# Cross-attention with residual and layer norms, then a routed feed-forward

A Trainium2 kernel in raw Bass, and a series of changes to it. Each change is traced through the code, then its result is given.

The kernel walks 32 sequences of 100 tokens in groups of four, with each engine running its own `step(g, b)` and n = g * GB + b. Matrix products run on tensor as three products of high and low halves; scalar writes the high halves, the exponentials and their sums, vector writes most of the low halves, the masking, the softmax peaks and reciprocals and the normalising, and gpsimd writes `rstd`, `kbd.lo`, most of `cT.lo` and the scaling of the probabilities. Scores and attention outputs share the PSUM tensor `A`, the chunk products and turned probabilities share two banks `Bk`, and turned rows pass through `C`. Counting semaphores order everything: each producer raises one per row, chunk or use, and each consumer waits for the count it needs. A second phase routes tokens to experts and runs the feed-forward passes.

## The inputs

The reference program's inputs, by name, type and shape:

~~~text
x: float32 [32, 100, 512]
ctx_1024: float32 [32, 722, 512]
L0_xattn_WQ: float32 [512, 512]
L0_xattn_WK: float32 [512, 512]
L0_xattn_WV: float32 [512, 512]
L0_xattn_Wfc: float32 [512, 512]
L0_xattn_bfc: float32 [512]
L0_ffn_gate_w: float32 [16, 512]
L0_ffn_Wg: float32 [16, 1024, 512]
L0_ffn_Wu: float32 [16, 1024, 512]
L0_ffn_Wd: float32 [16, 512, 1024]
L0_ffn_Ws_g: float32 [1024, 512]
L0_ffn_Ws_u: float32 [1024, 512]
L0_ffn_Ws_d: float32 [512, 1024]
~~~

## The kernel

This version passes the check below. Parts that the changes do not touch are left out, as marked.

~~~python
from contextlib import ExitStack
import numpy as np
import concourse.bass as bass
from concourse import mybir
P = 128
B, SQ, D = 32, 100, 512
NH = 16
DK = D // NH
KC = D // P
HC = P // DK
TOK = B * SQ
GB = 4
GT = GB * SQ
NG = B // GB
E = 16
F = 1024
FC = F // P
CAP = SQ * 2 // E
SLOTS = B * CAP
XT_N = SLOTS // P
CT = CAP // XT_N
TT = B * E // P
N0 = 512
SH = 1 + (TOK - N0) // SLOTS
EPS = 1e-5
NEG = -1e30
# ... lines 27 to 30 left out
ALU = mybir.AluOpType
ACT = mybir.ActivationFunctionType
AX = mybir.AxisListType
ds = bass.ds
def ge(eng, sem, value):
    if not isinstance(value, int) or value > 0:
        eng.wait_ge(sem, value)
def ge_apart(eng, passed, sem, value):
    ge(eng, sem, value)
    if not isinstance(value, int):
        eng.sem_inc(passed, 1)
class Halves:
    def __init__(self, ctx, nc, name, shape):
        self.hi = ctx.enter_context(nc.sbuf_tensor(name + "_hi", shape, f32r))
        self.lo = ctx.enter_context(nc.sbuf_tensor(name + "_lo", shape, f32r))
def product(nc, out, lhs, rhs, li, ri, first, last):
    nc.tensor.matmul(out, lhs.hi[li], rhs.hi[ri], start=first, stop=False)
    nc.tensor.matmul(out, lhs.hi[li], rhs.lo[ri], start=False, stop=False)
    return nc.tensor.matmul(out, lhs.lo[li], rhs.hi[ri], start=False, stop=last)
def low_part(eng, lo, whole, hi):
    return eng.tensor_tensor(lo, whole, hi.bitcast(f32), ALU.subtract)
def attention(nc, t, logits):
    ctx = ExitStack()
    with ctx:
        def sb(name, shape, dt=f32):
            return ctx.enter_context(nc.sbuf_tensor(name, shape, dt))
        def sem(name):
            return ctx.enter_context(nc.semaphore(name))
# ... lines 59 to 89 left out
        A = ctx.enter_context(nc.psum_tensor("psA", [P, KC, 512], f32))
        Bk = [ctx.enter_context(nc.psum_tensor(f"psB{i}", [P, 512], f32)) for i in range(2)]
        C = ctx.enter_context(nc.psum_tensor("psC", [P, 512], f32))
        Dk = ctx.enter_context(nc.psum_tensor("psD", [P, 512], f32))
        WS = 2 * len("kqvo")
        WB = 3
# ... lines 96 to 124 left out
        def stage(j):
            third = probs[:, :, :].rearrange("p i n -> p (i n)")[:, ds(j % WB * 2 * D, 2 * D)]
            return third.rearrange("p (k n) -> p k n", k=2)
        def part(m, j):
            return m[:, 2 * (j % 2):2 * (j % 2) + 2, :]
        def has(n):
            return not isinstance(n, int) or 0 <= n < B
        def has_next(g, b):
            return b == GB - 1 and not (isinstance(g, int) and g >= NG - 1)
        def uses_before(g, b):
            return 2 * KC * (min(g + 1, NG) if isinstance(g, int) else g + 1) + KC * (GB * g + b - 1)
        def uses_p(g, b, c):
            return uses_before(g, b) + (c + 2 if c >= 2 and has_next(g, b) else c) + 1
        def uses_kq(g, i):
            return uses_before(g, GB - 1) + (2, 3, 6, 7, 8, 9, 10, 11)[i] + 1
        def uses_kq_of(g, i):
            return i + 1 if isinstance(g, int) and g == 0 else uses_kq(g - 1, i)
        HH = NH // 2
# ... lines 143 to 156 left out
        def _(sp):
            def load_x(m, slot):
                sp.dma_start(xin[:, slot, :], t.x[ds(m * SQ, SQ), :]).then_inc(x_in[slot], 16)
            def load_w(j):
                src = t.w["kqvo"[j // 2]].rearrange("(k p) n -> p k n", p=P)
                sp.dma_start(stage(j), part(src, j)).then_inc(w_in[j % WB], 16)
            def load_ctx(g):
                sp.dma_start(craw[:, :, :], t.ctxT.rearrange("(k p) n -> p k n", p=P)
                             [:, :, ds(g * GT, GT)]).then_inc(ctx_in, 16)
# ... lines 166 to 171 left out
            for j in range(2, WS):
                ge(sp, w_lo, j - WB + 1)
                load_w(j)
                if j == WB:
                    sp.wait_ge(xn_done, 1)
                    load_x(4, 0)
            sp.dma_start(mask[:, :], t.mask).then_inc(consts_in, 16)
# ... lines 179 to 182 left out
            for m in range(5, 8):
                sp.wait_ge(xn_done, m - 3)
                load_x(m, m % GB)
            def step(g, b):
                n = g * GB + b
                if b == 3 and not (isinstance(g, int) and g >= NG - 2):
                    sp.wait_ge(ctx_lo, n + 5)
                    load_ctx(g + 2)
                if has(n + 8) and not (isinstance(g, int) and g >= NG - 2):
                    ge(sp, xn_done, n + 5)
                    load_x(n + 8, b)
                if has(n - 2):
                    sp.wait_ge(x2_done, n - 1)
                    sp.dma_start(t.x2[ds((n - 2) * SQ, SQ), :], x2[:, b % 2, :]).then_inc(x2_out[b % 2], 16)
                    sp.wait_ge(xn2_done, n - 1)
                    sp.dma_start(t.xn2[ds((n - 2) * SQ, SQ), :], xn2[:, :]).then_inc(xn2_out, 16)
                if has(n - 1):
                    ge(sp, x2_done, n - 1)
                    sp.dma_start(xres[:, :], t.x[ds((n - 1) * SQ, SQ), :]).then_inc(xres_in, 16)
                if b == 2 and has(n - 6):
                    sp.wait_ge(x2T_lo, n - 2)
                    for side, dst in ((x2T.hi, t.x2T_hi), (x2T.lo, t.x2T_lo)):
                        sp.dma_start(dst[:, :, ds((g - 1) * GT, GT)], side[:, :, :].bitcast(f32)).then_inc(x2T_out, 16)
            groups(sp, step)
            for i in range(2):
                sp.wait_ge(x2_out[i], 16 * B // 2)
            sp.wait_ge(xn2_out, 16 * B)
            sp.wait_ge(x2T_out, 32 * NG)
        @block.gpsimd
        def _(pool):
# ... lines 213 to 215 left out
            pool.affine_select(out=ident[:, :], in_=ident[:, :], compare_op=ALU.not_equal, fill=1.0,
                               base=0, pattern=[[-1, P]], channel_multiplier=1).then_inc(setup, 1)
            def rstd(mv, slot, stat, eps_done, done, count):
                ge_apart(pool, pool_passed, stat, count)
                var = mv[:, slot, 1:2]
                pool.tensor_scalar(var, var, EPS, None, ALU.add).then_inc(eps_done, 1)
                pool.wait_ge(eps_done, count)
                pool.tensor_tensor(var, var, half[:, :], ALU.pow).then_inc(done, 1)
            def ctx_split(m, b):
                pool.wait_ge(ctx_hi, m + 1)
                s = slice(b * SQ, (b + 1) * SQ)
                low_part(nc.gpsimd, cT.lo[:, :, s], craw[:, :, s], cT.hi[:, :, s]).then_inc(ctx_lo, 1)
            def kbd_split(n, b):
                ge(pool, S_full, n)
                pool.tensor_tensor(kbd.lo[:, :, :].rearrange("p c (j k) -> p c j k", j=HC),
                                   kT.lo[:, :, b * SQ:(b + 1) * SQ].bitcast(f32).unsqueeze(2)
                                   .broadcast_to([P, KC, HC, SQ]),
                                   own[:, :].unsqueeze(1).unsqueeze(3).broadcast_to([P, KC, HC, SQ]),
                                   ALU.mult).then_inc(kbd_lo, 1)
            rstd(mv1, 0, ln1_mv, ln1_eps, ln1_rstd, 1)
            pool.memset(kbd.hi[:, :, :].bitcast(f32), 0.0).then_inc(setup, 1)
            pool.memset(own[:, :], 0.0).then_inc(setup, 1)
            pool.wait_ge(setup, 5)
            pool.affine_select(out=own[:, :], in_=own[:, :], compare_op=ALU.is_ge, fill=1.0, base=-DK,
                               pattern=[[-DK, HC]], channel_multiplier=1).then_inc(setup, 1)
            pool.wait_ge(setup, 6)
            pool.affine_select(out=own[:, :], in_=own[:, :], compare_op=ALU.is_ge, fill=0.0, base=0,
                               pattern=[[-DK, HC]], channel_multiplier=1).then_inc(setup, 1)
            for b in range(GB):
                if b < 2:
                    ctx_split(b, b)
                rstd(mv1, (b + 1) % 2, ln1_mv, ln1_eps, ln1_rstd, b + 2)
            pool.wait_ge(setup, 7)
            pool.wait_ge(B_dve, KC)
            kbd_split(0, 0)
            def normalise(n, b, half):
                heads = slice(half * HH, (half + 1) * HH)
                scores = probs[0:SQ, b % 2, :].rearrange("p (h k) -> p h k", h=NH)[:, heads, :]
                pool.wait_ge(inverted, 2 * n + half + 1)
                pool.tensor_tensor(scores, scores, total[:, b % 2, heads].unsqueeze(2).broadcast_to([SQ, HH, SQ]),
                                   ALU.mult).then_inc(normed, 1)
            def step(g, b):
                n = g * GB + b
                if has(n + 4) and b == 3:
                    ctx_split(n + 4, b)
                if has(n - 2):
                    if isinstance(g, int) and g == 0 and b == 2:
                        pool.wait_ge(consts_in, 32)
                    pool.wait_ge(xres_in, 16 * (n - 1))
                    xr = xres[:, :]
                    pool.tensor_tensor(xr, xr, bias[:, :], ALU.add).then_inc(biased, 1)
                if has(n) and b < GB - 1:
                    kbd_split(n + 1, b + 1)
                if has_next(g, b):
                    pool.wait_ge(B_dve, uses_kq(g, KC - 1))
                    kbd_split(n + 1, 0)
                if has(n):
                    normalise(n, b, 0)
                if has(n - 2):
                    rstd(mv2, b % 2, ln2_mv, ln2_eps, ln2_rstd, n - 1)
                if has(n + 5):
                    rstd(mv1, (b + 1) % 2, ln1_mv, ln1_eps, ln1_rstd, n + 6)
                if has(n + 4) and b < 3:
                    ctx_split(n + 4, b)
                if has(n):
                    normalise(n, b, 1)
            groups(pool, step)
        @block.scalar
        def _(act):
            def copy(out, in_):
                return nc.scalar.activation(out, in_, ACT.Copy)
            def w_split(j):
                act.wait_ge(w_in[j % WB], 16 * (j // WB + 1))
                copy(part(w["kqvo"[j // 2]].hi, j), stage(j)).then_inc(w_hi, 1)
            def xT_split(m, b):
                act.wait_ge(xt_full, m + 1)
                copy(xT.hi[:, :, b * SQ:(b + 1) * SQ], C[:, 0:KC * SQ].rearrange("p (k n) -> p k n", k=KC))\
                    .then_inc(xT_hi, 1)
            def ctx_split(m, b, g):
                if b == 0:
                    act.wait_ge(ctx_in, 16 * (g + 1))
                s = slice(b * SQ, (b + 1) * SQ)
                copy(cT.hi[:, :, s], craw[:, :, s]).then_inc(ctx_hi, 1)
            def kbd_split(n, b):
                for j in range(HC):
                    q = slice(DK * j, DK * (j + 1))
                    last = copy(kbd.hi[q, :, j * SQ:(j + 1) * SQ], kT.hi[q, :, b * SQ:(b + 1) * SQ].bitcast(f32))
                last.then_inc(kbd_hi, 1)
# ... lines 304 to 311 left out
            act.wait_ge(setup, 5)
            def kq_hi(i, use):
                act.wait_ge(B_full, use)
                copy((kT if i < KC else qT).hi[:, i % KC, :], Bk[i % 2][:, 0:GT]).then_inc(B_act, 1)
            def v_split(b, n):
                act.wait_ge(V_full, n + 1)
                ge(act, PV_full, n - 1)
                copy(v[b % 2].hi[:, :], Dk[0:SQ, :]).then_inc(v_hi, 1)
# ... lines 320 to 325 left out
            def exponentials(n, b, c):
                if c % 2 == 0:
                    act.wait_ge(shift_done, 2 * n + c // 2 + 1)
                for h in range(c * HC, (c + 1) * HC):
                    scores = probs[0:SQ, b % 2, h * SQ:(h + 1) * SQ]
                    last = nc.scalar.activation(scores, scores, ACT.Exp, bias=peak[:, b % 2, h:h + 1], scale=DK ** -0.5,
                                                accum_out=total[:, b % 2, h:h + 1])
                if c % 2:
                    last.then_inc(exped, 1)
            def p_hi(g, b, c):
                act.wait_ge(B_full, uses_p(g, b, c))
                copy(pT.hi[:, c, :], Bk[c % 2][0:SQ, 0:HC * SQ]).then_inc(B_act, 1)
            def x2T_split(g, b, n):
                act.wait_ge(x2t_full, n - 2)
                o = (b + 1) % GB
                if o == 0 and not (isinstance(g, int) and g == 0):
                    ge(act, x2T_out, 32 * g)
                copy(x2T.hi[:, :, o * SQ:(o + 1) * SQ],
                     C[:, 0:KC * SQ].rearrange("p (k n) -> p k n", k=KC)).then_inc(x2T_hi, 1)
            def logits_turned_in(g):
                act.wait_ge(LG_full, g)
                copy(lgT[:, :], C[0:E, 0:GT]).then_inc(lgT_done, 1)
            def logits_out(g):
                act.wait_ge(LGt_full, g)
                copy(logits[:, ds((g - 1) * GB * E, GB * E)], C[0:SQ, 0:GB * E]).then_inc(lg_done, 1)
            def step(g, b):
                n = g * GB + b
                if has(n + 4) and b == 3:
                    ctx_split(n + 4, b, g + 1)
                if has(n) and b < GB - 1:
                    act.wait_ge(S_full, n + 1)
                    kbd_split(n + 1, b + 1)
                if has(n - 1):
                    ge(act, PV_full, n - 1)
                    for c in (0, 1):
                        p_hi(g, b, c)
                if has(n - 7) and b == 3:
                    logits_turned_in(g)
                if not has_next(g, b) and has(n - 1):
                    for c in (2, 3):
                        p_hi(g, b, c)
                if has(n):
                    exponentials(n, b, 0)
                if has_next(g, b):
                    for i in (0, 1):
                        kq_hi(i, uses_kq(g, i))
                if has(n - 7) and b == 3:
                    logits_out(g)
                if has(n + 4) and b == 3:
                    xT_split(n + 4, b)
                if has_next(g, b):
                    for c in (2, 3):
                        p_hi(g, b, c)
                    exponentials(n, b, 1)
                    for i in (2, 3):
                        kq_hi(i, uses_kq(g, i))
                    act.wait_ge(B_act, uses_kq(g, KC - 1))
                    kbd_split(n + 1, 0)
                if has(n + 4) and b < 3:
                    xT_split(n + 4, b)
                if has(n - 1):
                    act.wait_ge(PV_full, n)
                    ge(act, O_full, n - 1)
                    for j in range(HC):
                        q = slice(DK * j, DK * (j + 1))
                        copy(yT.hi[q, :, :], A[q, :, j * SQ:(j + 1) * SQ]).then_inc(y_hi, 1)
                if not has_next(g, b) and has(n):
                    exponentials(n, b, 1)
                if has_next(g, b):
# ... lines 395 to 400 left out
                if has(n + 1):
                    v_split(b + 1, n + 1)
                if has_next(g, b):
                    for i in (6, 7):
                        kq_hi(i, uses_kq(g, i))
                if has(n - 3) and b < 3:
                    x2T_split(g, b, n)
# ... lines 408 to 415 left out
        @block.vector
        def _(dve):
            def w_split(j):
                dve.wait_ge(w_hi, j + 1)
                low_part(nc.vector, part(w["kqvo"[j // 2]].lo, j), stage(j), part(w["kqvo"[j // 2]].hi, j)).then_inc(w_lo, 1)
            def ln1_first(m, slot, g_loads):
                dve.wait_ge(x_in[slot], 16 * g_loads)
                nc.vector.bn_stats(stats1[:, 0, :], xin[:, slot, :]).then_inc(ln1_stats, 1)
                ge(dve, xn_done, m - 1)
                ge_apart(dve, dve_passed, ln1_stats, m + 1)
                nc.vector.bn_aggr(mv1[:, slot % 2, :], stats1[:, 0, :]).then_inc(ln1_mv, 1)
            def ln1_second(m, slot):
                dve.wait_ge(ln1_rstd, m + 1)
                ge(dve, xt_full, m)
                nc.vector.tensor_scalar(xn[:, :], xin[:, slot, :], mv1[:, slot % 2, 0:1],
                                        mv1[:, slot % 2, 1:2], ALU.subtract, ALU.mult).then_inc(xn_done, 1)
            def xT_split(m, b):
                dve.wait_ge(xT_hi, m + 1)
                s = slice(b * SQ, (b + 1) * SQ)
                low_part(nc.vector, xT.lo[:, :, s], C[:, 0:KC * SQ].rearrange("p (k n) -> p k n", k=KC),
                         xT.hi[:, :, s]).then_inc(xT_lo, 1)
            ln1_first(0, 0, 1)
            ln1_second(0, 0)
            for b in (2, 3):
                dve.wait_ge(ctx_hi, b + 1)
                s = slice(b * SQ, (b + 1) * SQ)
                low_part(nc.vector, cT.lo[:, :, s], craw[:, :, s], cT.hi[:, :, s]).then_inc(ctx_lo, 1)
            for b in range(GB):
                w_split(2 * b)
                ln1_first(b + 1, (b + 1) % GB, 1 + (b + 1) // GB)
                w_split(2 * b + 1)
                xT_split(b, b)
                ln1_second(b + 1, (b + 1) % GB)
            dve.wait_ge(gate_hi, 1)
            low_part(nc.vector, gate.lo[:, :, :], gate_raw[:, :, :], gate.hi[:, :, :]).then_inc(gate_lo, 1)
            dve.wait_ge(consts_in, 32)
            def kq_lo(i, use):
                side = kT if i < KC else qT
                dve.wait_ge(B_act, use)
                low_part(nc.vector, side.lo[:, i % KC, :], Bk[i % 2][:, 0:GT], side.hi[:, i % KC, :]).then_inc(B_dve, 1)
            def v_split(b, n):
                dve.wait_ge(v_hi, n + 1)
                low_part(nc.vector, v[b % 2].lo[:, :], Dk[0:SQ, :], v[b % 2].hi[:, :]).then_inc(v_lo, 1)
# ... lines 459 to 461 left out
            def halves(n, b, half):
                heads = slice(half * HH, (half + 1) * HH)
                scores = probs[0:SQ, b % 2, :].rearrange("p (h k) -> p h k", h=NH)[:, heads, :]
                return scores, peak[:, b % 2, heads]
            def masks(g, n, b, half):
                scores, _ = halves(n, b, half)
                chunks = slice(half * KC // 2, (half + 1) * KC // 2)
                if half == 0:
                    dve.wait_ge(S_full, n + 1)
                    if not (isinstance(g, int) and g == 0 and b < 2):
                        dve.wait_ge(B_full, uses_p(g, b - 1, 3) if b else uses_p(g - 1, 3, 3))
                nc.vector.tensor_tensor(
                    scores.rearrange("p (c j) k -> p c j k", j=HC),
                    A[0:SQ, chunks, 0:HC * SQ].rearrange("p c (j k) -> p c j k", j=HC),
                    mask[:, :].unsqueeze(1).unsqueeze(1).broadcast_to([SQ, KC // 2, HC, SQ]),
                    ALU.add).then_inc(masked, 1)
            def peaks(n, b, half):
                scores, top = halves(n, b, half)
                dve.wait_ge(masked, 2 * n + half + 1)
                nc.vector.tensor_reduce(top, scores, AX.X, ALU.max).then_inc(peaked, 1)
                dve.wait_ge(peaked, 2 * n + half + 1)
                nc.vector.tensor_scalar(top, top, -DK ** -0.5, None, ALU.mult).then_inc(shift_done, 1)
            def invert(n, b, half):
                heads = slice(half * HH, (half + 1) * HH)
                dve.wait_ge(exped, 2 * n + half + 1)
                nc.vector.reciprocal(total[:, b % 2, heads], total[:, b % 2, heads]).then_inc(inverted, 1)
            def p_lo(g, b, c):
                dve.wait_ge(B_act, uses_p(g, b, c))
                low_part(nc.vector, pT.lo[:, c, :], Bk[c % 2][0:SQ, 0:HC * SQ], pT.hi[:, c, :]).then_inc(B_dve, 1)
            def x2T_split(b, n):
                dve.wait_ge(x2T_hi, n - 2)
                o = (b + 1) % GB
                low_part(nc.vector, x2T.lo[:, :, o * SQ:(o + 1) * SQ],
                         C[:, 0:KC * SQ].rearrange("p (k n) -> p k n", k=KC),
                         x2T.hi[:, :, o * SQ:(o + 1) * SQ]).then_inc(x2T_lo, 1)
            def residual(g, b, n):
                dve.wait_ge(O_full, n - 1)
                dve.wait_ge(biased, n - 1)
                stored = g * 2 + b // 2 - 1
                ge(dve, x2_out[b % 2], 16 * stored)
                nc.vector.tensor_tensor(x2[:, b % 2, :], Dk[0:SQ, :], xres[:, :], ALU.add).then_inc(x2_done, 1)
            def p_los(g, b, cs):
                for c in cs:
                    p_lo(g, b, c)
            def kq_los(g, chunks):
                for i in chunks:
                    kq_lo(i, uses_kq(g, i))
            def step(g, b):
                n = g * GB + b
                nxt = has_next(g, b)
                if has(n):
                    masks(g, n, b, 0)
                if has(n - 1):
                    p_los(g, b, (0, 1))
                if has(n):
                    masks(g, n, b, 1)
                    peaks(n, b, 0)
                if not nxt and has(n - 1):
                    p_los(g, b, (2, 3))
                if not nxt and has(n - 2):
                    residual(g, b, n)
                if has(n):
                    peaks(n, b, 1)
                if nxt:
                    kq_los(g, (0, 1))
                    xT_split(n + 4, b)
                    p_los(g, b, (2, 3))
                if nxt and has(n - 2):
                    residual(g, b, n)
                if nxt:
                    kq_los(g, (2, 3))
                if has(n + 4) and not nxt:
                    xT_split(n + 4, b)
                if nxt:
                    invert(n, b, 0)
                if has(n - 1):
                    for j in range(HC):
                        dve.wait_ge(y_hi, HC * (n - 1) + j + 1)
                        q = slice(DK * j, DK * (j + 1))
                        last = low_part(nc.vector, yT.lo[q, :, :], A[q, :, j * SQ:(j + 1) * SQ], yT.hi[q, :, :])
                    last.then_inc(y_lo, 1)
                if has(n - 2):
                    dve.wait_ge(x2_done, n - 1)
                    nc.vector.bn_stats(stats2[:, 0, :], x2[:, b % 2, :]).then_inc(ln2_stats, 1)
                    ge_apart(dve, dve_passed, ln2_stats, n - 1)
                    nc.vector.bn_aggr(mv2[:, b % 2, :], stats2[:, 0, :]).then_inc(ln2_mv, 1)
                if has(n) and not nxt:
                    invert(n, b, 0)
                if has(n + 5):
                    ln1_first(n + 5, (b + 1) % GB, g + 2 + (b + 1) // GB)
                if nxt:
                    kq_los(g, (4, 5))
                if has(n - 3) and b == 3:
                    x2T_split(b, n)
                if has(n + 1):
                    v_split(b + 1, n + 1)
                if has(n + 5):
                    ln1_second(n + 5, (b + 1) % GB)
                if nxt:
                    kq_los(g, (6, 7))
                if has(n - 2):
                    dve.wait_ge(ln2_rstd, n - 1)
                    ge(dve, x2t_full, n - 2)
                    ge(dve, xn2_out, 16 * (n - 2))
                    nc.vector.tensor_scalar(xn2[:, :], x2[:, b % 2, :], mv2[:, b % 2, 0:1],
                                            mv2[:, b % 2, 1:2], ALU.subtract, ALU.mult).then_inc(xn2_done, 1)
                if has(n - 3) and b < 3:
                    x2T_split(b, n)
                if has(n):
                    invert(n, b, 1)
            groups(dve, step)
        @block.tensor
        def _(pe):
            def turn(src, dst_full):
                for k in range(KC):
                    last = nc.tensor.transpose(C[:, k * SQ:(k + 1) * SQ], src[:, k * P:(k + 1) * P], ident[0:SQ, 0:SQ])
                last.then_inc(dst_full, 1)
            pe.wait_ge(setup, 3)
            for b in range(GB):
                pe.wait_ge(xn_done, b + 1)
                ge(pe, xT_lo, b)
                turn(xn, xt_full)
            def kq(i, use):
                if not isinstance(use, int) or use > 2:
                    pe.wait_ge(B_dve, use - 2)
                weights, moving = (w["k"], cT) if i < KC else (w["q"], xT)
                for k in range(KC):
                    last = product(nc, Bk[i % 2][:, 0:GT], weights, moving,
                                   (slice(None), k, slice((i % KC) * P, (i % KC + 1) * P)),
                                   (slice(None), k, slice(None)), k == 0, k == KC - 1)
                last.then_inc(B_full, 1)
            def values(b):
                tokens = slice(b % GB * SQ, (b % GB + 1) * SQ)
                for k in range(KC):
                    last = product(nc, Dk[0:SQ, :], cT, w["v"], (slice(None), k, tokens),
                                   (slice(None), k, slice(None)), k == 0, k == KC - 1)
                last.then_inc(V_full, 1)
# ... lines 599 to 607 left out
            values(0)
            def p_turn(g, b, n, c):
                if c % 2 == 0:
                    pe.wait_ge(normed, 2 * (n - 1) + c // 2 + 1)
                pe.wait_ge(B_dve, uses_p(g, b, c) - 2)
                for j in range(HC):
                    h = c * HC + j
                    last = nc.tensor.transpose(Bk[c % 2][0:SQ, j * SQ:(j + 1) * SQ],
                                               probs[0:SQ, (b + 1) % 2, h * SQ:(h + 1) * SQ], ident[0:SQ, 0:SQ])
                last.then_inc(B_full, 1)
            def x2_turn(g, b, n):
                pe.wait_ge(xn2_done, n - 2)
                if has(n + 4):
                    pe.wait_ge(xT_lo, n + 5)
                else:
                    ge(pe, x2T_lo, n - 3)
                    ge(pe, lg_done, g if b == 3 else g - 1)
                turn(xn2, x2t_full)
            def router(g, n):
                pe.wait_ge(x2T_lo, GB * g)
                if not isinstance(g, int) or g == 1:
                    pe.wait_ge(gate_lo, 1)
                for k in range(KC):
                    last = product(nc, C[0:E, 0:GT], gate, x2T, (slice(None), k, slice(None)),
                                   (slice(None), k, slice(None)), k == 0, k == KC - 1)
                last.then_inc(LG_full, 1)
            def router_turn(g):
                ge_apart(pe, pe_passed, lgT_done, g)
                for i in range(GB):
                    last = nc.tensor.transpose(C[0:SQ, i * E:(i + 1) * E], lgT[:, i * SQ:(i + 1) * SQ],
                                               ident[0:E, 0:E])
                last.then_inc(LGt_full, 1)
            def x_turn(g, b, n):
                pe.wait_ge(xn_done, n + 5)
                ge(pe, x2T_lo, n - 3)
                if b == 3:
                    ge(pe, lg_done, g)
                turn(xn, xt_full)
            def project(g, b, n):
                if isinstance(g, int) and g == 0 and b == 2:
                    pe.wait_ge(w_lo, 8)
                pe.wait_ge(y_lo, n - 1)
                if has(n):
                    pe.wait_ge(v_lo, n + 1)
                else:
                    pe.wait_ge(x2_done, n - 2)
                for c in range(KC):
                    last = product(nc, Dk[0:SQ, :], yT, w["o"], (slice(None), c, slice(None)),
                                   (slice(None), c, slice(None)), c == 0, c == KC - 1)
                last.then_inc(O_full, 1)
            def step(g, b):
                n = g * GB + b
                first_group = isinstance(g, int) and g == 0
                if has(n):
                    pe.wait_ge(kbd_hi, n + 1)
                    pe.wait_ge(kbd_lo, n + 1)
                    if b == 0:
                        pe.wait_ge(B_dve, uses_kq_of(g, 2 * KC - 1))
                    if first_group and b == 1:
                        pe.wait_ge(masked, 2)
                    ge(pe, y_lo, n - 1)
                    for c in range(KC):
                        last = product(nc, A[0:SQ, c, 0:HC * SQ], qT, kbd, (slice(None), c, slice(b * SQ, (b + 1) * SQ)),
                                       (slice(None), c, slice(None)), True, True)
                    last.then_inc(S_full, 1)
                if has(n - 1):
                    for c in (0, 1):
                        p_turn(g, b, n, c)
                if has(n - 7) and b == 3:
                    router(g, n)
                if has_next(g, b):
                    pe.wait_ge(ctx_lo, n + 5)
                    for i in (0, 1):
                        kq(i, uses_kq(g, i))
                if has(n - 7) and b == 3:
                    router_turn(g)
                if has_next(g, b):
                    x_turn(g, b, n)
                    p_turn(g, b, n, 2)
                if has(n - 2):
                    project(g, b, n)
                if has(n - 1) and not has_next(g, b):
                    p_turn(g, b, n, 2)
                if has(n - 1):
                    p_turn(g, b, n, 3)
                if has_next(g, b):
                    for i in (2, 3):
                        kq(i, uses_kq(g, i))
                if has(n + 4) and not has_next(g, b):
                    x_turn(g, b, n)
                if has(n - 1):
                    if has(n):
                        pe.wait_ge(masked, 2 * n + 2)
                    else:
                        pe.wait_ge(y_lo, n - 1)
                    for c in range(KC):
                        pe.wait_ge(B_dve, uses_p(g, b, c))
                        last = product(nc, A[:, c, 0:HC * SQ], v[(b + 1) % 2], pT,
                                       (slice(None), slice(c * P, (c + 1) * P)),
                                       (slice(None), c, slice(None)), True, True)
                    last.then_inc(PV_full, 1)
                if has_next(g, b):
                    pe.wait_ge(xT_lo, n + 5)
                    for i in (4, 5):
                        kq(i, uses_kq(g, i))
                if has(n - 3) and b == 3:
                    x2_turn(g, b, n)
                if has(n + 1):
# ... lines 716 to 718 left out
                    values(b + 1)
                if has_next(g, b):
                    for i in (6, 7):
                        kq(i, uses_kq(g, i))
                if has(n - 3) and b < 3:
                    x2_turn(g, b, n)
# ... lines 725 to 728 left out
def feed_forward(nc, t, logits):
    ctx = ExitStack()
    with ctx:
        def sb(name, shape, dt=f32):
            return ctx.enter_context(nc.sbuf_tensor(name, shape, dt))
        def sem(name):
            return ctx.enter_context(nc.semaphore(name))
        RG, RD = 4, 4
# ... lines 737 to 759 left out
        G = [ctx.enter_context(nc.psum_tensor(f"psG{i}", [P, 512], f32)) for i in range(2)]
        U = [ctx.enter_context(nc.psum_tensor(f"psU{i}", [P, 512], f32)) for i in range(2)]
        Y = [ctx.enter_context(nc.psum_tensor(f"psY{i}", [P, 512], f32)) for i in range(4)]
        X = Y[3]
# ... lines 764 to 781 left out
        ROUTED = 5
        def spec(p):
            return (N0, N0 // P) if isinstance(p, int) and p == 0 else (SLOTS, XT_N)
# ... lines 785 to 800 left out
        def shared_row(p):
            return 0 if isinstance(p, int) and p == 0 else N0 + (p - 1) * SLOTS
        def tiles_before(p):
            return 0 if isinstance(p, int) and p == 0 else p * XT_N + N0 // P - XT_N
# ... lines 805 to 816 left out
            def load_tokens(p, par):
                n, _ = spec(p)
                ge(sp, gu_full, FC * (p - 1))
                for dst, src in ((xT[par].hi, t.x2T_hi), (xT[par].lo, t.x2T_lo)):
                    sp.dma_start(dst[:, :, 0:n].bitcast(f32), src[:, :, ds(shared_row(p), n)]).then_inc(xt_in[par], 16)
# ... lines 822 to 825 left out
            def shared(p, par):
                if not (isinstance(p, int) and p == SH - 1):
                    load_tokens(p + 1, 1 - par)
                if isinstance(p, int) and p == SH - 1:
                    for f in range(FC):
                        load_unit(1, f)
            def expert(e, par):
                if not (isinstance(e, int) and e == E - 1):
                    for f in range(FC):
                        load_unit(e + 2, f)
            passes(sp, shared, expert)
        @block.gpsimd
        def _(pool):
# ... lines 839 to 843 left out
            def shared(p, par):
                for i in range(spec(p)[1]):
                    ge_apart(pool, pool_passed, base_out[i], 16 * p)
                    pool.dma_start(out_tile[:, i, :], t.x2[ds(shared_row(p) + i * P, P), :]).then_inc(base_in[i], 16)
                if isinstance(p, int) and p == 1:
                    pool.wait_ge(picked, TT)
# ... lines 850 to 856 left out
                if isinstance(p, int) and p == 2:
                    pool.wait_ge(slots_out, 16 * 2 * TT * XT_N)
                    for dst, src in ((idx, t.slot_row), (wgt, t.slot_w)):
                        pool.dma_start(dst[:, :], src.rearrange("k p -> p k"), allow_slow_non_contiguous=True).then_inc(idx_in, 16)
                if isinstance(p, int) and p == SH - 1:
                    pool.wait_ge(idx_in, 32)
# ... lines 863 to 866 left out
                if isinstance(p, int) and p == SH - 1:
                    for i in range(N0 // P):
                        pool.wait_ge(base_out[i], 16 * SH if i < XT_N else 16)
            def of_expert(table, e):
                return table[:, :].rearrange("p (i e) -> p i e", e=E)[:, :, ds(e, 1)]
# ... lines 872 to 895 left out
        def unit_weights(f, which, k):
            o = (which * KC + k) * P
            return slice(None), f, slice(o, o + P)
        @block.tensor
        def _(pe):
# ... lines 901 to 937 left out
            def turn_next(e):
                def after(f):
                    i = f // 2 - 1
                    if f % 2 or not 0 <= i < XT_N:
                        return
                    pe.wait_ge(gathered[i], 16 * (e + 1))
                    ge(pe, x_lo, XT_N * e + i)
                    for k in range(KC):
                        last = nc.tensor.transpose(X[:, k * P:(k + 1) * P], xg[:, i, k * P:(k + 1) * P], ident[:, :])
                    last.then_inc(xt_full, 1)
                return after
            def turn_probs(f):
# ... lines 950 to 969 left out
            def expert(e, par):
                p_is_expert[0] = True
                pe.wait_ge(x_lo, XT_N * (e + 1))
                ffn(e + SH, par, e + 1, None if isinstance(e, int) and e == E - 1 else turn_next(e + 1))
            passes(pe, shared, expert)
        @block.scalar
        def _(act):
            def copy(out, in_):
                return nc.scalar.activation(out, in_, ACT.Copy)
            def gu_split(s, f):
                act.wait_ge(gu_in[f % RG], 16 * (s * (FC // RG) + f // RG + 1))
                copy(gu.hi[:, f, :], gu_raw[:, f % RG, :]).then_inc(gu_hi, 1)
            def dn_split(s, f):
                act.wait_ge(dn_in[f % RD], 16 * (s * (FC // RD) + f // RD + 1))
                copy(dn.hi[:, f, :], dn_raw[:, f % RD, :]).then_inc(dn_hi, 1)
# ... lines 985 to 1010 left out
            def turned(e, par, i):
                act.wait_ge(xt_full, XT_N * e + i + 1)
                copy(xT[par].hi[:, :, i * P:(i + 1) * P], X[:, :].rearrange("p (k n) -> p k n", k=KC)).then_inc(x_hi, 1)
            def shared(p, par):
                last = isinstance(p, int) and p == SH - 1
                ffn(p, par, 0, last, 0 if last else None)
                if last:
                    act.wait_ge(dn_full, FC * SH)
                    dn_split(1, FC - 1)
# ... lines 1020 to 1033 left out
        def _(dve):
            def gu_split(s, f):
                dve.wait_ge(gu_hi, FC * s + f + 1)
                low_part(nc.vector, gu.lo[:, f, :], gu_raw[:, f % RG, :], gu.hi[:, f, :]).then_inc(gu_lo, 1)
            def dn_split(s, f):
                dve.wait_ge(dn_hi, FC * s + f + 1)
                low_part(nc.vector, dn.lo[:, f, :], dn_raw[:, f % RD, :], dn.hi[:, f, :]).then_inc(dn_lo, 1)
# ... lines 1041 to 1043 left out
            dve.wait_ge(route, 1)
            nc.vector.tensor_tensor(prob[:, :, :], lg, wide, ALU.subtract).then_inc(route, 1)
            dve.wait_ge(route_exp, 1)
            nc.vector.tensor_reduce(rstat[:, :], prob[:, :, :], AX.X, ALU.add).then_inc(route, 1)
            dve.wait_ge(route, 3)
            nc.vector.reciprocal(rstat[:, :], rstat[:, :]).then_inc(route, 1)
            dve.wait_ge(route, 4)
            nc.vector.tensor_tensor(prob[:, :, :], prob[:, :, :], wide, ALU.mult).then_inc(route, 1)
            for f in range(2):
                gu_split(0, f)
# ... lines 1054 to 1056 left out
                def link(ins):
                    picks_done[0] += 1
                    ins.then_inc(picks, 1)
                    dve.wait_ge(picks, picks_done[0])
# ... lines 1061 to 1073 left out
            def turned(e, par, i):
                dve.wait_ge(x_hi, XT_N * e + i + 1)
                s = slice(i * P, (i + 1) * P)
                low_part(nc.vector, xT[par].lo[:, :, s], X[:, :].rearrange("p (k n) -> p k n", k=KC),
                         xT[par].hi[:, :, s]).then_inc(x_lo, 1)
# ... lines 1079 to 1108 left out
            def expert(e, par):
                last = isinstance(e, int) and e == E - 1
                ffn(e + SH, par, e + 1, not last, None if last else e + 1)
                if not last:
                    dn_split(e + 2, FC - 1)
# ... lines 1114 to 1116 left out
def build(nc, t):
    nc_ctx = ExitStack()
    with nc_ctx:
        logits = nc_ctx.enter_context(nc.sbuf_tensor("logits", [SQ, B * E], f32))
        attention(nc, t, logits)
        feed_forward(nc, t, logits)
def kernel(x, ctx_1024, L0_xattn_WQ, L0_xattn_WK, L0_xattn_WV, L0_xattn_Wfc, L0_xattn_bfc, L0_ffn_gate_w,
# ... lines 1124 to 1126 left out
    def turned(w):
        return np.ascontiguousarray(np.asarray(w).T)
    def up_units(w):
        return w.reshape(-1, FC, P, KC, P).transpose(0, 4, 1, 3, 2)
    def with_shared(shared, experts):
        return np.concatenate([np.asarray(shared)[None], np.asarray(experts)])
# ... lines 1133 to 1148 left out
    ap = {n: nc.dram_tensor("in_" + n, a.shape, mybir.dt.from_np(a.dtype), kind="ExternalInput").ap()
# ... lines 1150 to 1153 left out
    t.out = nc.dram_tensor("out", (TOK, D), f32, kind="ExternalOutput").ap()
    t.x2 = nc.dram_tensor("after_attention", (TOK, D), f32, kind="Internal").ap()
    t.xn2 = nc.dram_tensor("after_attention_normed", (TOK, D), f32, kind="Internal").ap()
    t.x2T_hi = nc.dram_tensor("normed_turned_hi", (P, KC, TOK), f32, kind="Internal").ap()
    t.x2T_lo = nc.dram_tensor("normed_turned_lo", (P, KC, TOK), f32, kind="Internal").ap()
    t.slot_row = nc.dram_tensor("slot_row", (XT_N * E, P), u32, kind="Internal").ap()
    t.slot_w = nc.dram_tensor("slot_w", (XT_N * E, P), f32, kind="Internal").ap()
# ... lines 1161 to 1164 left out
~~~

## The check

Each version is built for the chip and then run in the instruction-level simulator with its race detector on. The run must end, and the outputs must be finite and agree with the reference within bounds. A version can fail by a data race (a PSUM bank conflict among them), a semaphore race, a deadlock, NaN or inf, wrong values, a read of memory that it has not written, or a refusal by the build. The simulator fills memory that was never written with NaN and refuses most reads of bytes that still belong to an earlier tile.

## Change 1, to the kernel above

~~~diff
--- before.py
+++ after.py
@@ -269,6 +269,8 @@
                 if has_next(g, b):
                     pool.wait_ge(B_dve, uses_kq(g, KC - 1))
                     kbd_split(n + 1, 0)
+                if has(n + 5):
+                    rstd(mv1, (b + 1) % 2, ln1_mv, ln1_eps, ln1_rstd, n + 6)
                 if has(n):
                     normalise(n, b, 0)
                 if has(n - 2):
@@ -359,6 +361,9 @@
                     ge(act, PV_full, n - 1)
                     for c in (0, 1):
                         p_hi(g, b, c)
+                if has(n) and b < GB - 1:
+                    act.wait_ge(S_full, n + 1)
+                    kbd_split(n + 1, b + 1)
                 if has(n - 7) and b == 3:
                     logits_turned_in(g)
                 if not has_next(g, b) and has(n - 1):
@@ -367,10 +372,11 @@
                 if has(n):
                     exponentials(n, b, 0)
                 if has_next(g, b):
-                    for i in (0, 1):
-                        kq_hi(i, uses_kq(g, i))
+                    kq_hi(0, uses_kq(g, 0))
                 if has(n - 7) and b == 3:
                     logits_out(g)
+                if has_next(g, b):
+                    kq_hi(1, uses_kq(g, 1))
                 if has(n + 4) and b == 3:
                     xT_split(n + 4, b)
                 if has_next(g, b):
@@ -419,6 +425,7 @@
                 dve.wait_ge(w_hi, j + 1)
                 low_part(nc.vector, part(w["kqvo"[j // 2]].lo, j), stage(j), part(w["kqvo"[j // 2]].hi, j)).then_inc(w_lo, 1)
             def ln1_first(m, slot, g_loads):
+                ge(dve, ln1_mv, m)
                 dve.wait_ge(x_in[slot], 16 * g_loads)
                 nc.vector.bn_stats(stats1[:, 0, :], xin[:, slot, :]).then_inc(ln1_stats, 1)
                 ge(dve, xn_done, m - 1)
@@ -509,6 +516,8 @@
             def step(g, b):
                 n = g * GB + b
                 nxt = has_next(g, b)
+                if has(n + 5):
+                    ln1_first(n + 5, (b + 1) % GB, g + 2 + (b + 1) // GB)
                 if has(n):
                     masks(g, n, b, 0)
                 if has(n - 1):
@@ -518,7 +527,7 @@
                     peaks(n, b, 0)
                 if not nxt and has(n - 1):
                     p_los(g, b, (2, 3))
-                if not nxt and has(n - 2):
+                if has(n - 2):
                     residual(g, b, n)
                 if has(n):
                     peaks(n, b, 1)
@@ -526,8 +535,6 @@
                     kq_los(g, (0, 1))
                     xT_split(n + 4, b)
                     p_los(g, b, (2, 3))
-                if nxt and has(n - 2):
-                    residual(g, b, n)
                 if nxt:
                     kq_los(g, (2, 3))
                 if has(n + 4) and not nxt:
@@ -547,8 +554,6 @@
                     nc.vector.bn_aggr(mv2[:, b % 2, :], stats2[:, 0, :]).then_inc(ln2_mv, 1)
                 if has(n) and not nxt:
                     invert(n, b, 0)
-                if has(n + 5):
-                    ln1_first(n + 5, (b + 1) % GB, g + 2 + (b + 1) // GB)
                 if nxt:
                     kq_los(g, (4, 5))
                 if has(n - 3) and b == 3:
@@ -643,6 +648,18 @@
                 if b == 3:
                     ge(pe, lg_done, g)
                 turn(xn, xt_full)
+            def attend(g, b, n, chunks):
+                if has(n):
+                    pe.wait_ge(masked, 2 * n + 2)
+                else:
+                    pe.wait_ge(y_lo, n - 1)
+                for c in chunks:
+                    pe.wait_ge(B_dve, uses_p(g, b, c))
+                    last = product(nc, A[:, c, 0:HC * SQ], v[(b + 1) % 2], pT,
+                                   (slice(None), slice(c * P, (c + 1) * P)),
+                                   (slice(None), c, slice(None)), True, True)
+                if c == KC - 1:
+                    last.then_inc(PV_full, 1)
             def project(g, b, n):
                 if isinstance(g, int) and g == 0 and b == 2:
                     pe.wait_ge(w_lo, 8)
@@ -661,51 +678,42 @@
                 if has(n):
                     pe.wait_ge(kbd_hi, n + 1)
                     pe.wait_ge(kbd_lo, n + 1)
-                    if b == 0:
-                        pe.wait_ge(B_dve, uses_kq_of(g, 2 * KC - 1))
                     if first_group and b == 1:
                         pe.wait_ge(masked, 2)
                     ge(pe, y_lo, n - 1)
                     for c in range(KC):
+                        if b == 0:
+                            pe.wait_ge(B_dve, uses_kq_of(g, KC + c))
                         last = product(nc, A[0:SQ, c, 0:HC * SQ], qT, kbd, (slice(None), c, slice(b * SQ, (b + 1) * SQ)),
                                        (slice(None), c, slice(None)), True, True)
                     last.then_inc(S_full, 1)
                 if has(n - 1):
                     for c in (0, 1):
                         p_turn(g, b, n, c)
+                if has(n - 2):
+                    project(g, b, n)
                 if has(n - 7) and b == 3:
                     router(g, n)
                 if has_next(g, b):
                     pe.wait_ge(ctx_lo, n + 5)
-                    for i in (0, 1):
-                        kq(i, uses_kq(g, i))
+                    kq(0, uses_kq(g, 0))
                 if has(n - 7) and b == 3:
                     router_turn(g)
                 if has_next(g, b):
+                    kq(1, uses_kq(g, 1))
                     x_turn(g, b, n)
-                    p_turn(g, b, n, 2)
-                if has(n - 2):
-                    project(g, b, n)
-                if has(n - 1) and not has_next(g, b):
-                    p_turn(g, b, n, 2)
                 if has(n - 1):
-                    p_turn(g, b, n, 3)
+                    for c in (2, 3):
+                        p_turn(g, b, n, c)
+                if has(n + 4) and not has_next(g, b):
+                    x_turn(g, b, n)
+                if has(n - 1):
+                    attend(g, b, n, (0, 1))
                 if has_next(g, b):
                     for i in (2, 3):
                         kq(i, uses_kq(g, i))
-                if has(n + 4) and not has_next(g, b):
-                    x_turn(g, b, n)
                 if has(n - 1):
-                    if has(n):
-                        pe.wait_ge(masked, 2 * n + 2)
-                    else:
-                        pe.wait_ge(y_lo, n - 1)
-                    for c in range(KC):
-                        pe.wait_ge(B_dve, uses_p(g, b, c))
-                        last = product(nc, A[:, c, 0:HC * SQ], v[(b + 1) % 2], pT,
-                                       (slice(None), slice(c * P, (c + 1) * P)),
-                                       (slice(None), c, slice(None)), True, True)
-                    last.then_inc(PV_full, 1)
+                    attend(g, b, n, (2, 3))
                 if has_next(g, b):
                     pe.wait_ge(xT_lo, n + 5)
                     for i in (4, 5):
~~~

The change moves `ln1_first`, `residual` and `project` earlier, adds an `rstd` call and a scalar `kbd_split` call, makes `qT` waits per chunk, and splits the attention product into two `attend` calls. Two things are to be checked: whether each row's variance in `mv1` goes through `rstd` exactly once, and whether `kbd_hi` rises exactly once for each filling of `kbd.hi`.

Gpsimd's `step` now holds `rstd(mv1, (b + 1) % 2, ln1_mv, ln1_eps, ln1_rstd, n + 6)` twice, before `normalise(n, b, 0)` and after the `mv2` call. Vector raises `ln1_mv` once per row, so the second call's wait is already met, and it applies `EPS` and `ALU.pow` to a finished value. That is a fault, but at n = 0 it stands behind `normalise`, which waits for `inverted` 1. `invert` needs `exped`, first raised by `exponentials(n, b, 1)`.

On scalar, `exponentials` comes after both calls of `kbd_split(n + 1, b + 1)`, so these are met first. At n = 0 `has(n - 1)` is false and the calls are adjacent. Each issues four copies into the same blocks of `kbd.hi`; the only wait between is `act.wait_ge(S_full, n + 1)`, already met. That wait covers none of the first call's copies, and no explicit drain stands between, so the second writes race with the first. Equal bytes mean that this race alone changes no value; the count does harm, since `kbd_hi` rises by two for each of these fillings where `pe.wait_ge(kbd_hi, n + 1)` counts one.

Verdict: it fails with a data race.

Result: the version failed with a data race.

~~~text
RaceCondition: Single-core race (core 0)
WRITE(kbd_hi) without proper synchronization with prior op WRITE(kbd_hi) which is Activation instruction #31, but this WRITE is only synchronized with Activation instructions through #29.
Prior Instruction I-801 : ACT Activation wait:S[S_full]>=1 out=[dt.float32r@kbd_hi_set:[[1600, 32], [400, 4], [1, 100]]] in=[dt.float32@kT_hi_set+100:[[1600, 32], [400, 4], [1, 100]], 0, 1, 0] func=ActivationFunctionType.Copy 
Current Instruction I-806 : ACT Activation wait:S[S_full]>=1 out=[dt.float32r@kbd_hi_set:[[1600, 32], [400, 4], [1, 100]]] in=[dt.float32@kT_hi_set+100:[[1600, 32], [400, 4], [1, 100]], 0, 1, 0] func=ActivationFunctionType.Copy 
~~~

## Change 2, to the kernel above

~~~diff
--- before.py
+++ after.py
@@ -221,6 +221,17 @@
                 pool.tensor_scalar(var, var, EPS, None, ALU.add).then_inc(eps_done, 1)
                 pool.wait_ge(eps_done, count)
                 pool.tensor_tensor(var, var, half[:, :], ALU.pow).then_inc(done, 1)
+            def xn_apply(m, slot):
+                ge_apart(pool, pool_passed, xt_full, m)
+                ge_apart(pool, pool_passed, ln1_rstd, m + 1)
+                pool.tensor_scalar(xn[:, :], xin[:, slot, :], mv1[:, slot % 2, 0:1],
+                                   mv1[:, slot % 2, 1:2], ALU.subtract, ALU.mult).then_inc(xn_done, 1)
+            def xn2_apply(n, b):
+                ge_apart(pool, pool_passed, x2t_full, n - 2)
+                ge_apart(pool, pool_passed, xn2_out, 16 * (n - 2))
+                ge_apart(pool, pool_passed, ln2_rstd, n - 1)
+                pool.tensor_scalar(xn2[:, :], x2[:, b % 2, :], mv2[:, b % 2, 0:1],
+                                   mv2[:, b % 2, 1:2], ALU.subtract, ALU.mult).then_inc(xn2_done, 1)
             def ctx_split(m, b):
                 pool.wait_ge(ctx_hi, m + 1)
                 s = slice(b * SQ, (b + 1) * SQ)
@@ -269,12 +280,14 @@
                 if has_next(g, b):
                     pool.wait_ge(B_dve, uses_kq(g, KC - 1))
                     kbd_split(n + 1, 0)
+                if has(n + 5):
+                    rstd(mv1, (b + 1) % 2, ln1_mv, ln1_eps, ln1_rstd, n + 6)
+                    xn_apply(n + 5, (b + 1) % GB)
                 if has(n):
                     normalise(n, b, 0)
                 if has(n - 2):
                     rstd(mv2, b % 2, ln2_mv, ln2_eps, ln2_rstd, n - 1)
-                if has(n + 5):
-                    rstd(mv1, (b + 1) % 2, ln1_mv, ln1_eps, ln1_rstd, n + 6)
+                    xn2_apply(n, b)
                 if has(n + 4) and b < 3:
                     ctx_split(n + 4, b)
                 if has(n):
@@ -419,6 +432,7 @@
                 dve.wait_ge(w_hi, j + 1)
                 low_part(nc.vector, part(w["kqvo"[j // 2]].lo, j), stage(j), part(w["kqvo"[j // 2]].hi, j)).then_inc(w_lo, 1)
             def ln1_first(m, slot, g_loads):
+                ge(dve, ln1_mv, m)
                 dve.wait_ge(x_in[slot], 16 * g_loads)
                 nc.vector.bn_stats(stats1[:, 0, :], xin[:, slot, :]).then_inc(ln1_stats, 1)
                 ge(dve, xn_done, m - 1)
@@ -445,7 +459,6 @@
                 ln1_first(b + 1, (b + 1) % GB, 1 + (b + 1) // GB)
                 w_split(2 * b + 1)
                 xT_split(b, b)
-                ln1_second(b + 1, (b + 1) % GB)
             dve.wait_ge(gate_hi, 1)
             low_part(nc.vector, gate.lo[:, :, :], gate_raw[:, :, :], gate.hi[:, :, :]).then_inc(gate_lo, 1)
             dve.wait_ge(consts_in, 32)
@@ -499,6 +512,7 @@
                 dve.wait_ge(biased, n - 1)
                 stored = g * 2 + b // 2 - 1
                 ge(dve, x2_out[b % 2], 16 * stored)
+                ge(dve, xn2_done, n - 3)
                 nc.vector.tensor_tensor(x2[:, b % 2, :], Dk[0:SQ, :], xres[:, :], ALU.add).then_inc(x2_done, 1)
             def p_los(g, b, cs):
                 for c in cs:
@@ -509,6 +523,8 @@
             def step(g, b):
                 n = g * GB + b
                 nxt = has_next(g, b)
+                if has(n + 5):
+                    ln1_first(n + 5, (b + 1) % GB, g + 2 + (b + 1) // GB)
                 if has(n):
                     masks(g, n, b, 0)
                 if has(n - 1):
@@ -541,30 +557,21 @@
                         last = low_part(nc.vector, yT.lo[q, :, :], A[q, :, j * SQ:(j + 1) * SQ], yT.hi[q, :, :])
                     last.then_inc(y_lo, 1)
                 if has(n - 2):
+                    ge(dve, ln2_mv, n - 2)
                     dve.wait_ge(x2_done, n - 1)
                     nc.vector.bn_stats(stats2[:, 0, :], x2[:, b % 2, :]).then_inc(ln2_stats, 1)
                     ge_apart(dve, dve_passed, ln2_stats, n - 1)
                     nc.vector.bn_aggr(mv2[:, b % 2, :], stats2[:, 0, :]).then_inc(ln2_mv, 1)
                 if has(n) and not nxt:
                     invert(n, b, 0)
-                if has(n + 5):
-                    ln1_first(n + 5, (b + 1) % GB, g + 2 + (b + 1) // GB)
                 if nxt:
                     kq_los(g, (4, 5))
                 if has(n - 3) and b == 3:
                     x2T_split(b, n)
                 if has(n + 1):
                     v_split(b + 1, n + 1)
-                if has(n + 5):
-                    ln1_second(n + 5, (b + 1) % GB)
                 if nxt:
                     kq_los(g, (6, 7))
-                if has(n - 2):
-                    dve.wait_ge(ln2_rstd, n - 1)
-                    ge(dve, x2t_full, n - 2)
-                    ge(dve, xn2_out, 16 * (n - 2))
-                    nc.vector.tensor_scalar(xn2[:, :], x2[:, b % 2, :], mv2[:, b % 2, 0:1],
-                                            mv2[:, b % 2, 1:2], ALU.subtract, ALU.mult).then_inc(xn2_done, 1)
                 if has(n - 3) and b < 3:
                     x2T_split(b, n)
                 if has(n):
~~~

The change defines `xn_apply` and `xn2_apply` on gpsimd, calls them in its `step`, removes vector normalising from the prologue loop and `step`, and moves `ln1_first` earlier with added waits. Two things are to be checked: whether `residual` overwrites a slot of `x2` only after `xn2_apply` has read it, and whether `xn_done` reaches every count that the prologue's `turn` loop awaits.

At step n, `residual` writes `x2[:, b % 2, :]` for row n - 2. The slot last held row n - 4, which `xn2_apply` reads in gpsimd's step n - 2. The first call, at n = 2, raises `xn2_done` to 1, so that call raises it to n - 3. `ge(dve, xn2_done, n - 3)` stands before the write, and this place holds.

`xn_done` is raised once by `ln1_second(0, 0)` and otherwise only by `xn_apply`, called in gpsimd's `step` for rows from 5 on. Tensor's prologue turns row 0, raising `xt_full` to 1, and at b = 1 waits for `xn_done` 2. Vector's `xT_split(1, 1)` waits for `xT_hi` 2, which scalar raises only past `act.wait_ge(xt_full, m + 1)`, here 2. Behind that wait sits `ln1_first(3, ...)`, so `ln1_mv` stays at 3 after rows 0, 1 and 2.

Gpsimd's prologue `rstd` at b = 2 waits for `ln1_mv` 4. Gpsimd therefore never enters `step`, where the only other raises of `xn_done` are, and the circle closes.

Verdict: it deadlocks.

Result: the version deadlocked.

~~~text
DeadlockException: Deadlock detected!
simulate(): machine quiescent with 19 timeline(s) still parked — deadlock:
  core 0 I-1825: parked on SemWait { wait: SyncWait { sync_type: semaphore, id: 122, ant_name: Some("xT_hi_s"), wait_mode: sem_ge_imm, wait_value: Some(2), wait_reg: None }, receive_overhead_ns: 7 }
  core 0 I-1827: parked on DeviceAcquire { device: Engine { engine: DVE, component: WAIT_STAGE }, role: OTHER, parts: DeviceParts { mask: 65535, mode: 0 } }
  core 0 I-1829: parked on DeviceAcquire { device: Engine { engine: DVE, component: WAIT_STAGE }, role: OTHER, parts: DeviceParts { mask: 65535, mode: 0 } }
  core 0 I-2940: parked on SemWait { wait: SyncWait { sync_type: semaphore, id: 120, ant_name: Some("xn_done"), wait_mode: sem_ge_imm, wait_value: Some(2), wait_reg: None }, receive_overhead_ns: 12 }
[cut]
~~~

## Change 3, to the kernel above

~~~diff
--- before.py
+++ after.py
@@ -661,12 +661,12 @@
                 if has(n):
                     pe.wait_ge(kbd_hi, n + 1)
                     pe.wait_ge(kbd_lo, n + 1)
-                    if b == 0:
-                        pe.wait_ge(B_dve, uses_kq_of(g, 2 * KC - 1))
                     if first_group and b == 1:
                         pe.wait_ge(masked, 2)
                     ge(pe, y_lo, n - 1)
                     for c in range(KC):
+                        if b == 0:
+                            pe.wait_ge(B_dve, uses_kq_of(g, KC + c))
                         last = product(nc, A[0:SQ, c, 0:HC * SQ], qT, kbd, (slice(None), c, slice(b * SQ, (b + 1) * SQ)),
                                        (slice(None), c, slice(None)), True, True)
                     last.then_inc(S_full, 1)
~~~

The change replaces the tensor queue's single wait on `B_dve` for the last `qT` chunk, at the first sequence of a group, with one wait before each chunk's product. Two things are to be checked: whether `uses_kq_of(g, KC + c)` is the count at which both halves of `qT` chunk `c` are written, and whether `kbd_hi`, `kbd_lo` and `y_lo` cover everything else the first product needs.

`kq_lo` with i = KC + c writes `qT.lo` chunk c after `dve.wait_ge(B_act, use)`, which `kq_hi` raises when the high half is written. In group 0 the count is i + 1, so 5 to 8. Later, vector's last step of a group raises `B_dve` for p 0, 1, kq 0, 1, p 2, 3, kq 2 to 7. Chunks 4 to 7 are raises 9 to 12, matching entries 8, 9, 10, 11 plus 1 in `uses_kq`. The Trainium skill's PSUM page calls VectorE's queue strict FIFO, so count `uses_kq_of(g, KC + c)` means both halves of chunk c are written.

The first product also reads `kbd` chunk 0 and writes bank 0 of `A`. `kbd_hi` and `kbd_lo` at n + 1 cover both fillings. The last readers of `A` are the copies into `yT`; vector's blocks wait for `y_hi`, and `y_lo` n - 1 follows the last of them. At n = 0 nothing used `A` before.

The wait at c = 3 equals the removed one, so later instructions start under the same counts, and no count grew.

Verdict: it passes the check.

Result: the version passed the check.
